# SBUF placement of the second down-projection weight ring (`wd_b`) among the expert-phase buffers of an adaLN attention plus MoE kernel

A Trainium2 kernel in raw Bass, reviewed for correctness before it was run.

## The reference

~~~python
import numpy as np
import jax
import jax.numpy as jnp
def _softmax(x, axis=-1):
    return jax.nn.softmax(x, axis=axis)
def _gelu(x):
    return jax.nn.gelu(x, approximate=True)
def _silu(x):
    return jax.nn.silu(x)
def _sigmoid(x):
    return jax.nn.sigmoid(x)
def _layernorm(x, axis=-1, eps=1e-05):
    m = jnp.mean(x, axis=axis, keepdims=True)
    v = jnp.var(x, axis=axis, keepdims=True)
    return (x - m) / jnp.sqrt(v + eps)
def _scatter_add(tgt, idx, src, axis=0):
    return tgt.at[idx].add(src)
def _segment_sum(src, seg, n):
    return jax.ops.segment_sum(src, seg, n)
kernel_name = 'mk_adaln_d1_jaxref_r8_17d791'
def setup_inputs(seed: int=0):
    np.random.seed(seed)
    _w = jnp.asarray
    def _L0_attn_setup():
        import jax, jax.numpy as jnp
        import numpy as np
        B, S, H = (2, 256, 256)
        NH, NKV, HD = (16, 8, 128)
        WINDOW = 128
        THETA = 100000.0
        def _rope(x, cos, sin):
            d2 = x.shape[-1] // 2
            x1, x2 = (x[..., :d2], x[..., d2:])
            c = cos[None, :, None, :]
            s = sin[None, :, None, :]
            return jnp.concatenate([x1 * c - x2 * s, x2 * c + x1 * s], axis=-1)
        def _causal_conv2(x, w):
            x_prev = jnp.pad(x, ((0, 0), (1, 0), (0, 0), (0, 0)))[:, :-1]
            return w[None, None, :, 0:1] * x_prev + w[None, None, :, 1:2] * x
        key = jax.random.key(seed)
        ks = jax.random.split(key, 5)
        hidden = jax.random.normal(ks[0], (B, S, H), jnp.float32)
        W_pack = jax.random.normal(ks[1], (H, NH * HD + 2 * NKV * HD), jnp.float32) * H ** (-0.5)
        W_o = jax.random.normal(ks[2], (NH * HD, H), jnp.float32) * (NH * HD) ** (-0.5)
        conv_k = jax.nn.softmax(jax.random.normal(ks[3], (NKV, 2), jnp.float32), axis=-1)
        conv_v = jax.nn.softmax(jax.random.normal(ks[4], (NKV, 2), jnp.float32), axis=-1)
        return {'hidden': hidden, 'W_pack': W_pack, 'W_o': W_o, 'conv_k': conv_k, 'conv_v': conv_v}
    _L0_attn_in = _L0_attn_setup()
    def _L0_ffn_setup():
        import jax, jax.numpy as jnp
        import numpy as np
        B, S, H = (2, 256, 256)
        E, K, F = (32, 4, 176)
        FS = 704
        EPS = 1e-06
        CAP = 128
        key = jax.random.key(seed)
        ks = jax.random.split(key, 10)
        s = 0.02
        return {'hidden_states': jax.random.normal(ks[0], (B, S, H), jnp.float32), 'w_norm': 1.0 + 0.02 * jax.random.normal(ks[1], (H,), jnp.float32), 'w_router': s * jax.random.normal(ks[2], (H, E), jnp.float32), 'w_gate': s * jax.random.normal(ks[3], (E, H, F), jnp.float32), 'w_up': s * jax.random.normal(ks[4], (E, H, F), jnp.float32), 'w_down': s * jax.random.normal(ks[5], (E, F, H), jnp.float32), 'sw_gate': s * jax.random.normal(ks[6], (H, FS), jnp.float32), 'sw_up': s * jax.random.normal(ks[7], (H, FS), jnp.float32), 'sw_down': s * jax.random.normal(ks[8], (FS, H), jnp.float32), 'w_shared_gate': s * jax.random.normal(ks[9], (H, 1), jnp.float32)}
    _L0_ffn_in = _L0_ffn_setup()
    _L0_c = _w((lambda *s: np.random.randn(*s).astype(np.float32) * 0.05)(8, 256))
    _L0_wmod = _w((lambda *s: np.random.randn(*s).astype(np.float32) * 0.05)(256, 6 * 256) * 256 ** (-0.5))
    _d = {'L0_attn_hidden': _L0_attn_in['hidden'], 'L0_attn_W_pack': _L0_attn_in['W_pack'], 'L0_attn_W_o': _L0_attn_in['W_o'], 'L0_attn_conv_k': _L0_attn_in['conv_k'], 'L0_attn_conv_v': _L0_attn_in['conv_v'], 'L0_ffn_w_norm': _L0_ffn_in['w_norm'], 'L0_ffn_w_router': _L0_ffn_in['w_router'], 'L0_ffn_w_gate': _L0_ffn_in['w_gate'], 'L0_ffn_w_up': _L0_ffn_in['w_up'], 'L0_ffn_w_down': _L0_ffn_in['w_down'], 'L0_ffn_sw_gate': _L0_ffn_in['sw_gate'], 'L0_ffn_sw_up': _L0_ffn_in['sw_up'], 'L0_ffn_sw_down': _L0_ffn_in['sw_down'], 'L0_ffn_w_shared_gate': _L0_ffn_in['w_shared_gate'], 'L0_c': _L0_c, 'L0_wmod': _L0_wmod}
    _x0 = _d['L0_attn_hidden']
    _d['L0_attn_hidden'] = jax.random.normal(jax.random.fold_in(jax.random.key(seed), 1), (8, 256, 256), dtype=_x0.dtype)
    del _x0
    return _d
def reference(L0_attn_hidden, L0_attn_W_pack, L0_attn_W_o, L0_attn_conv_k, L0_attn_conv_v, L0_ffn_w_norm, L0_ffn_w_router, L0_ffn_w_gate, L0_ffn_w_up, L0_ffn_w_down, L0_ffn_sw_gate, L0_ffn_sw_up, L0_ffn_sw_down, L0_ffn_w_shared_gate, L0_c, L0_wmod):
    def _L0_attn_ref(hidden, W_pack, W_o, conv_k, conv_v):
        import jax, jax.numpy as jnp
        import numpy as np
        B, S, H = (2, 256, 256)
        NH, NKV, HD = (16, 8, 128)
        WINDOW = 128
        THETA = 100000.0
        def _rope(x, cos, sin):
            d2 = x.shape[-1] // 2
            x1, x2 = (x[..., :d2], x[..., d2:])
            c = cos[None, :, None, :]
            s = sin[None, :, None, :]
            return jnp.concatenate([x1 * c - x2 * s, x2 * c + x1 * s], axis=-1)
        def _causal_conv2(x, w):
            x_prev = jnp.pad(x, ((0, 0), (1, 0), (0, 0), (0, 0)))[:, :-1]
            return w[None, None, :, 0:1] * x_prev + w[None, None, :, 1:2] * x
        b, s, _ = hidden.shape
        qkv = hidden @ W_pack
        q = qkv[..., :NH * HD].reshape(b, s, NH, HD)
        k = qkv[..., NH * HD:NH * HD + NKV * HD].reshape(b, s, NKV, HD)
        v = qkv[..., NH * HD + NKV * HD:].reshape(b, s, NKV, HD)
        inv_freq = 1.0 / THETA ** (jnp.arange(0, HD, 2, dtype=jnp.float32) / HD)
        freqs = jnp.outer(jnp.arange(s, dtype=jnp.float32), inv_freq)
        cos, sin = (jnp.cos(freqs), jnp.sin(freqs))
        q = _rope(q, cos, sin)
        k = _rope(k, cos, sin)
        k = _causal_conv2(k, conv_k)
        v = _causal_conv2(v, conv_v)
        group = NH // NKV
        k = jnp.repeat(k, group, axis=2)
        v = jnp.repeat(v, group, axis=2)
        scores = jnp.einsum('bqhd,bkhd->bhqk', q, k) / jnp.sqrt(jnp.float32(HD))
        i = jnp.arange(s)[:, None]
        j = jnp.arange(s)[None, :]
        mask = (j <= i) & (i - j < WINDOW)
        scores = jnp.where(mask[None, None], scores, jnp.finfo(scores.dtype).min)
        probs = jax.nn.softmax(scores, axis=-1)
        out = jnp.einsum('bhqk,bkhd->bqhd', probs, v).reshape(b, s, NH * HD)
        return out @ W_o
    def _L0_ffn_ref(hidden_states, w_norm, w_router, w_gate, w_up, w_down, sw_gate, sw_up, sw_down, w_shared_gate):
        import jax, jax.numpy as jnp
        import numpy as np
        B, S, H = (2, 256, 256)
        E, K, F = (32, 4, 176)
        FS = 704
        EPS = 1e-06
        CAP = 128
        inp = hidden_states
        xf = inp.astype(jnp.float32)
        var = jnp.mean(xf * xf, axis=-1, keepdims=True)
        x = (w_norm * (xf * jax.lax.rsqrt(var + EPS))).astype(inp.dtype)
        Bq, Sq, Hq = x.shape
        x = x.reshape(-1, Hq)
        T = Bq * Sq
        logits = x @ w_router
        probs = jax.nn.softmax(logits.astype(jnp.float32), axis=-1)
        w_topk, sel = jax.lax.top_k(probs, K)
        w_topk = w_topk.astype(x.dtype)
        flat_e = sel.reshape(-1)
        order = jnp.argsort(flat_e)
        sorted_e = flat_e[order]
        counts = jnp.zeros((E,), jnp.int32).at[flat_e].add(1)
        starts = jnp.cumsum(counts) - counts
        pos = jnp.arange(T * K) - starts[sorted_e]
        tok = order // K
        valid = pos < CAP
        dest = jnp.where(valid, pos, CAP)
        buf = jnp.zeros((E, CAP + 1, Hq), x.dtype).at[sorted_e, dest].set(x[tok])
        buf = buf[:, :CAP]
        g = jnp.einsum('ech,ehf->ecf', buf, w_gate)
        u = jnp.einsum('ech,ehf->ecf', buf, w_up)
        y = jnp.einsum('ecf,efh->ech', jax.nn.silu(g) * u, w_down)
        wv = w_topk.reshape(-1)[order] * valid.astype(x.dtype)
        gath = y[sorted_e, jnp.minimum(pos, CAP - 1)]
        out = jnp.zeros((T, Hq), x.dtype).at[tok].add(gath * wv[:, None])
        sh = jax.nn.silu(x @ sw_gate) * (x @ sw_up) @ sw_down
        sh = jax.nn.sigmoid(x @ w_shared_gate) * sh
        out = out + sh
        return inp + out.reshape(Bq, Sq, Hq)
    x = L0_attn_hidden
    mod = (_silu(L0_c) @ L0_wmod).reshape(L0_c.shape[0], 6, 1, -1)
    sa, ca, ga, sb, cb, gb = (mod[:, 0], mod[:, 1], mod[:, 2], mod[:, 3], mod[:, 4], mod[:, 5])
    ga = (2 * (ga >= 0) - 1) * jnp.maximum(jnp.abs(ga), 0.25)
    gb = (2 * (gb >= 0) - 1) * jnp.maximum(jnp.abs(gb), 0.25)
    h = _layernorm(x, axis=-1) * (1 + ca) + sa
    x = x + ga * _L0_attn_ref(h, L0_attn_W_pack, L0_attn_W_o, L0_attn_conv_k, L0_attn_conv_v)
    h = _layernorm(x, axis=-1) * (1 + cb) + sb
    x = x + gb * _L0_ffn_ref(h, L0_ffn_w_norm, L0_ffn_w_router, L0_ffn_w_gate, L0_ffn_w_up, L0_ffn_w_down, L0_ffn_sw_gate, L0_ffn_sw_up, L0_ffn_sw_down, L0_ffn_w_shared_gate)
    return x
_drawn_inputs = setup_inputs
def setup_inputs(seed=0):
    import zlib
    import numpy as np
    out = dict(_drawn_inputs(seed))
    spreads = {}
    factors = {'L0_attn_conv_k': 4.403,
     'L0_attn_conv_v': 4.121,
     'L0_ffn_w_norm': 8.0,
     'L0_ffn_w_router': 8.0,
     'L0_ffn_w_gate': 8.0,
     'L0_ffn_w_up': 8.0,
     'L0_ffn_w_down': 8.0,
     'L0_ffn_sw_gate': 8.0,
     'L0_ffn_sw_up': 8.0,
     'L0_ffn_sw_down': 8.0,
     'L0_ffn_w_shared_gate': 8.0}
    for name, (base, spread) in spreads.items():
        noise = np.random.default_rng([zlib.crc32(name.encode()), seed]).standard_normal(out[name].shape)
        drawn = base * np.exp(spread * noise) if base else spread * noise
        out[name] = jnp.asarray(drawn.astype(out[name].dtype))
    for name, factor in factors.items():
        out[name] = (out[name] * factor).astype(out[name].dtype)
    return out
~~~

## The kernel before

This version failed with a data race:

~~~text
RaceCondition: Single-core race (core 0)
WRITE(wd_b) without proper synchronization with prior op READ(xn) that updates st_scat to 640, but this WRITE only waited on st_scat >= 512. Both are SDMA packets (numbered per (queue, engine) ring, over the whole run, in the order their producers registered them): prior is packets on SWDGE queue 0 (qPoolDynamic) engines 0,1,2,3,4,5,6,7,8,9,10,11,12,13,14,15 (#39 on engine 0); current is packets on HWDGE queue of SP (qSPDynamicHW) engines 0,1,2,3,4,5,6,7,8,9,10 (#69 on engine 0): different DMA queues, and nothing but a waited semaphore orders packets across queues. Remedy: wait the earlier DMA [cut]
Prior Instruction I-2871 :  PL DMACopy out=[dt.float32@slot_rows_set:[[289, 4096], [1, 289]]] in=[dt.float32@xn_set+289:[[2312, 128], [1, 289]], dt.int32@sidx_set+7:[[16, 128], [1, 1]], R[Pool_val_4095_2869]] queue=qPoolDynamic mode=Copy oob_is_err=False cce_op=AluOpType.bypass single_packet=False ant_dge_precooked=False  update:S[st_scat]+=16
Current Instruction I-149 :  SP DMACopy out=[dt.float32@wd_b_set:[[2048, 88], [512, 2], [1, 512]]] in=[dt.float32@in_9_dram_set+360448:[[512, 88], [45056, 2], [1, 512]]] queue=qSPDynamicHW mode=Copy oob_is_err=True cce_op=AluOpType.bypass single_packet=False ant_dge_precooked=True  update:S[ld_wd4]+=16
~~~

Parts that the change does not touch are left out, as marked.

~~~python
from contextlib import ExitStack
import concourse.bass as bass
from concourse import mybir
F32 = mybir.dt.float32
F32R = mybir.dt.float32r
I32 = mybir.dt.int32
ALU = mybir.AluOpType
ACT = mybir.ActivationFunctionType
AXX = mybir.AxisListType.X
PN = 128
B, S, H = 8, 256, 256
HC = H // PN
NH, NKV, HD = 16, 8, 128
E, TOPK, F, CAP = 32, 4, 176, 128
FH = F // 2
FS = 704
FT = -(-FS // PN)
FB = (FT - 1) * PN
FR = FS - FB
NPAIR = B // 2
LAST = NPAIR - 1
TOK = 2 * S
TT = TOK // PN
GROUPS = NKV
UNITS = 4 * GROUPS
NU = UNITS * NPAIR
QKV = (NH + 2 * NKV) * HD
LN_EPS, RMS_EPS = 1e-5, 1e-6
ROPE_OF = {0: 0, 1: 1, 3: 2}
PROB_FLOOR = -87.34
SENTINEL, TAKEN = 1.0, -1000.0
SKIP = 2 * E * CAP
RING = 12
WD_A = 8
HALF = RING // 2
LCOL = 64
LEAD = 4
W_ORDER = (4, 0, 6, 1, 5, 2, 7, 3)
WC = QKV // 8
W_FREE = NU - UNITS // 2
SW_PARTS = 4
SWC = 2 * FS // SW_PARTS
NSUM = 3
ROW = H + E + 1
TOKEN = H + E
NQSW, NOT = 3, 4
def adaln_block(nc, x, w_pack, w_o, conv_k, conv_v, w_norm, w_router, w_gate, w_up, w_down, sw_gate, sw_up,
                sw_down, w_sgate, c_in, wmod, cos_t, sin_t, mask_t, ident_t, tri_t, ebase_t, out):
    ctx = ExitStack()
    with ctx:
        def sb(name, shape, dt=F32, where=ctx):
            return where.enter_context(nc.sbuf_tensor(name, shape, dt))
        def sem(name):
            return ctx.enter_context(nc.semaphore(name))
        mod_d = nc.dram_tensor("mod_rows", [B, 4 * H], F32, kind="Internal").ap()
        slots_d = nc.dram_tensor("slot_rows", [E * CAP, ROW], F32, kind="Internal").ap()
        acc_d = [nc.dram_tensor(f"expert_sum{i}", [B * S + PN, H], F32, kind="Internal").ap() for i in range(NSUM)]
        base_d = nc.dram_tensor("residual_rows", [B * S, H], F32, kind="Internal").ap()
        xnt_d = nc.dram_tensor("xn_transposed", [NPAIR, PN, 2, HC, TOK], F32, kind="Internal").ap()
        cosT = sb("cosT", [PN, S])
        sinT = sb("sinT", [PN, S])
        mask = sb("mask", [PN, 3 * PN])
        ident = sb("ident", [PN, PN])
        tri = sb("tri", [PN, PN])
        ones = sb("ones", [PN, PN])
        ebase = sb("ebase", [PN, E])
        wnorm = sb("wnorm", [PN, H])
        cwk = sb("cwk", [PN, 2 * NKV])
        cwv = sb("cwv", [PN, 2 * NKV])
        modT = sb("modT", [PN, 4, B])
        scT = sb("scT", [PN, HC, B])
        wr = sb("wr", [PN, HC, E + 2])
        wr_hi = sb("wr_hi", [PN, HC, E + 2], F32R)
        wr_lo = sb("wr_lo", [PN, HC, E + 2], F32R)
        blank = sb("blank", [PN, ROW])
        blank_no = sb("blank_no", [PN, 1], I32)
        token_no = sb("token_no", [PN, NPAIR * TT], I32)
        token = sb("token", [PN, NPAIR, TT])
        slot_id = sb("slot_id", [PN, E])
        sgate = sb("sgate", [PN, NPAIR, TT])
        carry = sb("carry", [PN, TT + 1, E])
        att = ExitStack()
        hT_hi = sb("hT_hi", [PN, 2, HC, TOK], F32R, att)
        hT_lo = sb("hT_lo", [PN, 2, HC, TOK], F32R, att)
        hst = sb("hst", [PN, HC, TOK], F32, att)
        qsw = sb("qsw", [PN, NQSW, TOK], F32, att)
        qr = sb("qr", [PN, 2, 2, TOK], F32, att)
        kr = sb("kr", [PN, TOK], F32, att)
        k0 = sb("k0", [PN, 2, S + 1], F32, att)
        v0 = sb("v0", [PN, 2, S + 1], F32, att)
        kc = sb("kc", [PN, 2, TOK], F32, att)
        vT = sb("vT", [PN, TOK], F32, att)
        vN = sb("vN", [PN, 2, TOK], F32, att)
        rows8 = ExitStack()
        c_sb = sb("c_sb", [B, H], F32, rows8)
        sc = sb("sc", [B, H], F32, rows8)
        rows8.close()
        prob = sb("prob", [PN, 2, 3 * PN], F32, att)
        pT = sb("pT", [PN, 2, 3 * PN], F32, att)
        oT = sb("oT", [PN, NOT, S], F32, att)
        wo = sb("wo", [PN, NH, H], F32, att)
        xin = sb("xin", [PN, TT, H], F32, att)
        nmax = sb("nmax", [PN, 4, 2], F32, att)
        rsum = sb("rsum", [PN, 4, 2], F32, att)
        rinv = sb("rinv", [PN, 4, 2], F32, att)
        st1 = sb("st1", [PN, TT, 6], F32, att)
        mv1 = sb("mv1", [PN, TT, 2], F32, att)
        rstd1 = sb("rstd1", [PN, 2, TT], F32, att)
        xres = sb("xres", [PN, TT, H], F32, att)
        bcm = sb("bcm", [PN, 2, 4 * H], F32, att)
        mods = ExitStack()
        wm = sb("wm", [PN, HC, 6 * H], F32, mods)
        mod = sb("mod", [B, 4 * H], F32, mods)
        gabs = sb("gabs", [B, H], F32, mods)
        gsgn = sb("gsgn", [B, H], F32, mods)
        mods.close()
        xnT_hi = sb("xnT_hi", [PN, HC, TOK], F32R, att)
        xnT_lo = sb("xnT_lo", [PN, HC, TOK], F32R, att)
        yg = sb("yg", [PN, 2, 2, H], F32, att)
        h2 = sb("h2", [PN, TT, H], F32, att)
        xn = sb("xn", [PN, 2, TT, ROW], F32, att)
        st2 = sb("st2", [PN, TT, 6], F32, att)
        mv2 = sb("mv2", [PN, TT, 2], F32, att)
        rstd2 = sb("rstd2", [PN, 2, TT], F32, att)
        rms = sb("rms", [PN, 3, TT], F32, att)
        zz = sb("zz", [PN, TT, E + TOPK], F32, att)
        top8 = sb("top8", [PN, TT, 8], F32, att)
        key8 = sb("key8", [PN, TT, 8], F32, att)
        red = sb("red", [PN, 4, TT], F32, att)
        ex = sb("ex", [PN, TT, E], F32, att)
        chosen = sb("chosen", [PN, TT, E], F32, att)
        key = sb("key", [PN, TT, E], F32, att)
        late = sb("late", [PN, TT, TOPK], F32, att)
        sidx = sb("sidx", [PN, TT * TOPK], I32, att)
        zz2 = sb("zz2", [PN, TT, E + TOPK], F32, att)
        kept = sb("kept", [PN, TT, E], F32, att)
        proj_w = ExitStack()
        w_hi, w_lo, wraw = {}, {}, {}
        for j in W_ORDER:
            w_hi[j] = sb(f"w_hi{j}", [PN, HC, WC], F32R, proj_w)
            raws = ExitStack()
            wraw[j] = sb(f"wraw{j}", [PN, HC, WC], F32, raws)
            raws.close()
            w_lo[j] = sb(f"w_lo{j}", [PN, HC, WC], F32R, proj_w)
        proj_w.close()
        exps = ExitStack()
        sw_hi = sb("sw_hi", [PN, HC, 2 * FS], F32R, exps)
        sw_stack = ExitStack()
        swraw = sb("swraw", [PN, HC, 2 * FS], F32, sw_stack)
        sw_stack.close()
        sw_lo = sb("sw_lo", [PN, HC, 2 * FS], F32R, exps)
        rings = ExitStack()
        wgu = sb("wgu", [PN, RING, 2, HC, F], F32, rings)
        wd_a = sb("wd_a", [FH, WD_A, 2, H], F32, rings)
        rings.close()
        late_sums = sb("late_sums", [PN, NPAIR - 1, NSUM, TT, H], F32, exps)
        exps.close()
        att.close()
        xs_hi = sb("xs_hi", [PN, 2, HC, TOK], F32R)
        xs_lo = sb("xs_lo", [PN, 2, HC, TOK], F32R)
        hs = sb("hs", [PN, FT, TOK])
        sg2 = sb("sg2", [PN, 2, TOK])
        swd = sb("swd", [PN, FT, H])
        shrow = sb("shrow", [PN, NPAIR * TT, H])
        sums_at = ExitStack()
        first_sums = sb("first_sums", [PN, NSUM, TT, H], F32, sums_at)
        sums_at.close()
        xe = sb("xe", [PN, RING, ROW])
        xeT = sb("xeT", [PN, 2, H])
        sgl = sb("sgl", [PN, 2, F])
        hh = sb("hh", [PN, 2, F])
        hhT = sb("hhT", [FH, 2, 2 * PN])
        ye = sb("ye", [PN, RING, H])
        slot_w = sb("slot_w", [PN, E])
        slot_token = sb("slot_token", [PN, E], I32)
        gball = sb("gball", [PN, B, H])
        fin = sb("fin", [PN, NPAIR, TT, H])
        wd_b = sb("wd_b", [FH, RING - WD_A, 2, H])
        def down_of(i, n=1):
            return wd_a[:, i:i + n, :, :] if i < WD_A else wd_b[:, i - WD_A:i - WD_A + n, :, :]
        def sums(q, i):
            return first_sums[:, i, :, :] if q == 0 else late_sums[:, q - 1, i, :, :]
        def bank(name):
            return ctx.enter_context(nc.psum_tensor(name, [PN, 512], F32))
        PJ = [bank("PJ0"), bank("PJ1")]
        U = [bank("U0"), bank("U1"), bank("U2")]
        OUT = [bank("OUT0"), bank("OUT1")]
        XB = bank("XB")
        SC = (U[0], U[1])
        PT = (U[2], OUT[0])
        YE = (OUT[1], XB)
        DN = (OUT[1], U[2])
        def xnt_bank(p, b):
            return OUT[0] if (p, b) == (LAST, 1) else XB
        GU = ((PJ[0], PJ[1]), (U[0], U[1]))
        GU_FLUSH = (U[2], XB)
        def gu_banks(q, f):
            return GU_FLUSH if (q, f) == (0, 1) else GU[f % 2]
        ld_c, ld_ident, ld_wm, ld_xin, ld_xres, ld_bcm = sem("ld_c"), sem("ld_ident"), sem("ld_wm"), sem("ld_xin"), sem("ld_xres"), sem("ld_bcm")
        ld_wmr, ld_const, ld_wr, ld_wo = sem("ld_wmr"), sem("ld_const"), sem("ld_wr"), sem("ld_wo")
        ld_w = [sem(f"ld_w{j}") for j in range(8)]
        st_mod, st_zero, st_base, st_xnt, st_scat = sem("st_mod"), sem("st_zero"), sem("st_base"), sem("st_xnt"), sem("st_scat")
        silu_done, sct_ps, sct_done, mod_ps, rows_done, mod_done, modt_ps, modt_done = (
            sem(n) for n in ("silu_done", "sct_ps", "sct_done", "mod_ps", "rows_done", "mod_done", "modt_ps", "modt_done"))
        w_hi_done, w_lo_done, wr_hi_done, wr_lo_done, fills = (
            sem(n) for n in ("w_hi_done", "w_lo_done", "wr_hi_done", "wr_lo_done", "fills"))
        dve_own, act_own, pool_own = sem("dve_own"), sem("act_own"), sem("pool_own")
        var1, rstd1_done, xhat_done, ht_ps, ht_used, h_hi_done, h_lo_done = (
            sem(n) for n in ("var1", "rstd1_done", "xhat_done", "ht_ps", "ht_used", "h_hi_done", "h_lo_done"))
        pj_ps, pj_act, pj_dve, t2_done, rope_done, k0_done, kc_done, vt_ps, vn_done = (
            sem(n) for n in ("pj_ps", "pj_act", "pj_dve", "t2_done", "rope_done", "k0_done", "kc_done", "vt_ps", "vn_done"))
        sc_ps, sneg_done, exp_done, rinv_done, norm_done, pt_ps, pt_done, pv_ps, ot_done = (
            sem(n) for n in ("sc_ps", "sneg_done", "exp_done", "rinv_done", "norm_done", "pt_ps", "pt_done", "pv_ps", "ot_done"))
        y_ps, yg_done, x1_done, var2, rstd2_done, h2_done, rms_done, xn_done, base_done = (
            sem(n) for n in ("y_ps", "yg_done", "x1_done", "var2", "rstd2_done", "h2_done", "rms_done", "xn_done", "base_done"))
        xnt_ps, xnt_hi_done, xnt_lo_done, lg_ps, z_done, ex_done, chosen_done, pos_ps, pos_used, route_done, probs_done, carried = (
            sem(n) for n in ("xnt_ps", "xnt_hi_done", "xnt_lo_done", "lg_ps", "z_done", "ex_done", "chosen_done", "pos_ps", "pos_used", "route_done", "probs_done", "carried"))
        ld_gu = [sem(f"ld_gu{i}") for i in range(HALF)]
        ld_wd = [sem(f"ld_wd{i}") for i in range(HALF)]
        ld_xe = [sem(f"ld_xe{i}") for i in range(HALF)]
        xe_ps, xe_done, told, gu_ps, sgl_done, hh_done, hh_ps, hht_done, ye_ps, ye_done = (
            sem(n) for n in ("xe_ps", "xe_done", "told", "gu_ps", "sgl_done", "hh_done", "hh_ps", "hht_done", "ye_ps", "ye_done"))
        ld_sw, ld_swd, ld_gb = sem("ld_sw"), sem("ld_swd"), sem("ld_gb")
        ld_xs = [sem("ld_xs0"), sem("ld_xs1")]
        ld_bas = [sem(f"ld_bas{q}") for q in range(NPAIR)]
        ld_sums = [sem(f"ld_sums{q}") for q in range(NPAIR)]
        st_acc = [sem(f"st_acc{i}") for i in range(NSUM)]
        st_accz = sem("st_accz")
        gated, based = sem("gated"), sem("based")
        st_out = [sem("st_out0"), sem("st_out1")]
        fin_done = [sem(f"fin_done{q}") for q in range(NPAIR)]
        sw_hi_done, sw_lo_done, sh_ps, sg2_done, hs_done, dn_ps, shrow_done = (
            sem(n) for n in ("sw_hi_done", "sw_lo_done", "sh_ps", "sg2_done", "hs_done", "dn_ps", "shrow_done"))
        class Chain:
            def __init__(self, eng, own):
                self.eng, self.own, self.n = eng, own, 0
            def __call__(self, ins):
                ins.then_inc(self.own, 1)
                self.n += 1
                self.eng.wait_ge(self.own, self.n)
        W_FIRST = 3
        W_STEPS = (0, 3, 5, 8, 13)
        MOD_STEPS = (14, 17)
        def head_of(l):
            g = l // 4
            return (NH + g, 2 * g, NH + NKV + g, 2 * g + 1)[l % 4]
        def w_chunks(l):
            return W_ORDER.index(head_of(l) * HD // WC) + 1
        def x_pair(p):
            return x[bass.ds(p * TOK, TOK), :].rearrange("(t p) h -> p t h", p=PN)
        def rows(ap, row):
            return ap[bass.ds(row, PN), :]
        def both(ap):
            return ap.unsqueeze(1).broadcast_to([PN, 2, S])
        def pair3(ap):
            return ap.rearrange("p (b s) -> p b s", b=2)
        def rope_number(m):
            return 3 * (m // 4) + ROPE_OF[m % 4]
        def rope_buffer(m):
            g, r = m // 4, m % 4
            return kr[:, :] if r == 0 else qr[:, 0 if r == 1 else 1, g % 2, :]
        def later(n):
            return not isinstance(n, int) or n > 0
        def post_step(n):
            p, l = divmod(n, UNITS)
            return p - 1, l
        def next_step(n):
            p, l = divmod(n, UNITS)
            return p + 1, l
        STEPS = range(-LEAD, NU + 3)
        block = ctx.enter_context(nc.Block())
        @block.sync
        def _(sp):
            sp.dma_start(c_sb[:, :], c_in).then_inc(ld_c, 16)
            sp.dma_start(ident[:, :], ident_t).then_inc(ld_ident, 16)
            sp.dma_start(xin[:, :, :], x_pair(0)).then_inc(ld_xin, 16)
            wm_src = wmod.rearrange("(c p) n -> p c n", p=PN)
            sp.dma_start(wm[:, :, 0:2 * H], wm_src[:, :, 0:2 * H]).then_inc(ld_wm, 16)
            def w_load(j):
                sp.dma_start(wraw[j][:, :, :],
                             w_pack.rearrange("(c p) n -> p c n", p=PN)[:, :, j * WC:(j + 1) * WC]).then_inc(ld_w[j], 16)
            for j in W_ORDER[:W_FIRST]:
                w_load(j)
            for j in W_ORDER[W_FIRST:]:
                w_load(j)
            sp.dma_start(wo[:, :, :], w_o.rearrange("(n p) h -> p n h", p=PN)).then_inc(ld_wo, 16)
            sp.dma_start(wm[:, :, 2 * H:6 * H], wm_src[:, :, 2 * H:6 * H]).then_inc(ld_wmr, 16)
            def next_x(p):
                sp.wait_ge(ht_ps, HC * p)
                sp.dma_start(xin[:, :, :], x_pair(p)).then_inc(ld_xin, 16)
            next_x(1)
            sp.wait_ge(fills, 4)
            sp.dma_start(wr[:, :, 0:E], w_router.rearrange("(c p) e -> p c e", p=PN)).then_inc(ld_wr, 16)
            sp.dma_start(wr[:, :, E:E + 1], w_sgate.rearrange("(c p) e -> p c e", p=PN), allow_slow_non_contiguous=True).then_inc(ld_wr, 16)
            sp.wait_ge(fills, 9)
            sp.dma_start(slots_d.rearrange("(s e) h -> s e h", e=E), blank[:, :].unsqueeze(1).broadcast_to([PN, E, ROW])).then_inc(st_zero, 16)
            sp.wait_ge(mod_done, 1)
            sp.dma_start(mod_d, mod[:, :]).then_inc(st_mod, 16)
            sp.wait_ge(st_mod, 16)
            def pair_loads(p):
                if p > 0:
                    sp.wait_ge(base_done, 2 * p)
                for b in range(2):
                    sp.dma_start(bcm[:, b, :], mod_d[2 * p + b:2 * p + b + 1, :].rearrange("a n -> (a n)")
                                 .partition_broadcast(PN)).then_inc(ld_bcm, 16)
                sp.dma_start(xres[:, :, :], x_pair(p)).then_inc(ld_xres, 16)
            def pair_stores(p):
                sp.wait_ge(base_done, 2 * p + 2)
                sp.dma_start(base_d[bass.ds(p * TOK, TOK), :].rearrange("(t p) h -> p t h", p=PN), h2[:, :, :]).then_inc(st_base, 16)
                sp.wait_ge(xnt_hi_done, 2 * p + 2)
                sp.wait_ge(xnt_lo_done, 2 * p + 2)
                for part, src in ((0, xnT_hi), (1, xnT_lo)):
                    sp.dma_start(xnt_d[p, :, part, :, :], src[:, :, :].bitcast(F32)).then_inc(st_xnt, 16)
            pair_loads(0)
            for d in acc_d:
                sp.dma_start(d.rearrange("(a p) h -> p a h", p=PN),
                             blank[:, 0:H].unsqueeze(1).broadcast_to([PN, B * S // PN + 1, H])).then_inc(st_accz, 16)
            for p in range(NPAIR - 1):
                if p + 2 < NPAIR:
                    next_x(p + 2)
                if p == NPAIR - 2:
                    sp.wait_ge(pj_ps, W_FREE)
                    for at, tail, src in ((0, 2 * FB + FR, sw_gate), (FB, 2 * FB, sw_up)):
                        cols = src.rearrange("(c p) f -> p c f", p=PN)
                        sp.dma_start(swraw[:, :, at:at + FB], cols[:, :, 0:FB]).then_inc(ld_sw, 16)
                        sp.dma_start(swraw[:, :, tail:tail + FR], cols[:, :, FB:FS]).then_inc(ld_sw, 16)
                pair_stores(p)
                pair_loads(p + 1)
            def shared_inputs(q):
                for dst, part in ((xs_hi, 0), (xs_lo, 1)):
                    sp.dma_start(dst[:, q % 2, :, :].bitcast(F32), xnt_d[q, :, part, :, :]).then_inc(ld_xs[q % 2], 16)
            sp.wait_ge(pj_ps, NU)
            sp.wait_ge(st_xnt, 32 * 2)
            shared_inputs(0)
            shared_inputs(1)
            def gate_up_weights(e, i):
                two = slice(2 * i, 2 * i + 2)
                for g, src in enumerate((w_gate, w_up)):
                    sp.dma_start(wgu[:, two, g, :, :].rearrange("p e c f -> p e (c f)"),
                                 src[bass.ds(e, 2), :, :].rearrange("a (p c) f -> p a (c f)", p=PN)).then_inc(ld_gu[i], 16)
            def down_weights(e, i):
                two = slice(2 * i, 2 * i + 2)
                sp.dma_start(down_of(2 * i, 2).rearrange("p e c h -> p e (c h)"),
                             w_down[bass.ds(e, 2), :, :].rearrange("a (p c) h -> p a (c h)", p=FH)).then_inc(ld_wd[i], 16)
            sp.wait_ge(y_ps, 2 * NPAIR)
            sp.dma_start(swd[:, 0:FT - 1, :], sw_down[0:(FT - 1) * PN, :].rearrange("(t p) h -> p t h", p=PN)).then_inc(ld_swd, 16)
            sp.dma_start(swd[0:FS - (FT - 1) * PN, FT - 1, :], sw_down[(FT - 1) * PN:FS, :]).then_inc(ld_swd, 16)
            for i in range(HALF):
                sp.wait_ge(sh_ps, min(i + 2, FT))
                gate_up_weights(2 * i, i)
                down_weights(2 * i, i)
            pair_stores(LAST)
            sp.wait_ge(sh_ps, FT)
            shared_inputs(2)
            def slot_rows(e, i):
                sp.dma_start(xe[:, 2 * i:2 * i + 2, :], slots_d.rearrange("(s e) h -> s e h", e=E)[:, e:e + 2, :]).then_inc(ld_xe[i], 16)
            def residual(q):
                sp.dma_start(fin[:, q, :, :], base_d[q * TOK:(q + 1) * TOK, :].rearrange("(t p) h -> p t h", p=PN)).then_inc(ld_bas[q], 16)
            sp.wait_ge(st_base, 16 * NPAIR)
            sp.wait_ge(st_xnt, 32 * NPAIR)
            sp.wait_ge(lg_ps, NPAIR)
            sp.dma_start(gball[:, :, :], mod_d[:, 3 * H:4 * H].partition_broadcast(PN)).then_inc(ld_gb, 16)
            for q in range(NPAIR):
                residual(q)
            sp.wait_ge(st_scat, 16 * NPAIR * TT * TOPK)
            for i in range(HALF):
                slot_rows(2 * i, i)
            sp.wait_ge(sh_ps, 2 * FT)
            shared_inputs(3)
            for e in range(RING, E, 2):
                i = (e // 2) % HALF
                sp.wait_ge(gu_ps, e + 2 - RING)
                gate_up_weights(e, i)
                sp.wait_ge(ye_ps, e + 2 - RING)
                down_weights(e, i)
            for i in range(NSUM):
                sp.wait_ge(st_acc[i], 16 * len(range(i, E, NSUM)))
            for q in (0, LAST, 1, 2):
# ... lines 379 to 386 left out
        def _(act):
# ... lines 388 to 553 left out
            def expert_slot(n):
# ... lines 555 to 559 left out
                if 0 <= n - 2 < E:
                    act.wait_ge(hh_ps, n - 1)
                    if n - 2 >= 2:
                        act.wait_ge(ye_ps, n - 3)
                    act.activation(hhT[:, (n - 2) % 2, :], PT[(n - 2) % 2][0:FH, 0:2 * PN], ACT.Copy).then_inc(hht_done, 1)
                if n % 2 == 1 and n - 1 + RING < E:
                    e = n - 1 + RING
                    i = (e // 2) % HALF
                    act.wait_ge(xe_ps, e + 2 - RING)
                    act.wait_ge(told, (e - RING) // 2 + 1)
                    act.dma_start(xe[:, 2 * i:2 * i + 2, :], slots_d.rearrange("(s e) h -> s e h", e=E)[:, e:e + 2, :]).then_inc(ld_xe[i], 16)
            silu_of(0, 0)
# ... lines 572 to 601 left out
        def _(pool):
# ... lines 603 to 643 left out
            FIRST_SCATTER = 26
            SCATTERS = {}
# ... lines 646 to 685 left out
            PRODUCT = {4: 1, 6: 2, 7: 3, 9: 4, 10: 5, 12: 6}
            TILE = {2: 0, 13: 1, 15: 2}
# ... lines 688 to 693 left out
            def add_rows(e):
# ... lines 695 to 697 left out
                pool.indirect_dma_start(out=acc_d[e % NSUM], out_offset=bass.IndirectOffsetOnAxis(ap=slot_token[:, e:e + 1], axis=0),
                                        in_=ye[:, e % RING, :], in_offset=None, bounds_check=B * S + PN - 1,
                                        oob_is_err=True, compute_op=ALU.add).then_inc(st_acc[e % NSUM], 16)
            def gate_of(q):
# ... lines 702 to 735 left out
        def _(dve):
# ... lines 737 to 1017 left out
            def expert_slot(n):
                if n < E:
# ... lines 1020 to 1023 left out
                    if n % 2 == 0:
                        i = n % RING
                        flat = xe[:, :, :].rearrange("p i r -> p (i r)")
                        at = i * ROW + H + n
                        dve.wait_ge(ld_xe[i // 2], 16 * (n // RING + 1))
                        dve.tensor_copy(slot_w[:, n:n + 2], flat[:, at:at + ROW + 2:ROW + 1])
                        dve.tensor_copy(slot_token[:, n:n + 2], xe[:, i:i + 2, TOKEN]).then_inc(told, 1)
# ... lines 1031 to 1036 left out
                if 0 <= n - 3 < E:
                    e = n - 3
                    dve.wait_ge(ye_ps, e + 1)
                    dve.wait_ge(told, e // 2 + 1)
                    if e >= RING:
                        dve.wait_ge(st_acc[(e - RING) % NSUM], 16 * ((e - RING) // NSUM + 1))
                    dve.tensor_scalar(ye[:, e % RING, :], YE[e % 2][:, 0:H], slot_w[:, e:e + 1], None, ALU.mult).then_inc(ye_done, 1)
            def combine(q, step):
                a = sums(q, 0)
# ... lines 1046 to 1089 left out
        def _(pe):
# ... lines 1091 to 1301 left out
            def expert_slot(n):
                if n < E:
                    if n % 2 == 0:
                        pe.wait_ge(ld_xe[(n // 2) % HALF], 16 * (n // RING + 1))
                    if n >= 2:
                        pe.wait_ge(xe_done, n - 1)
                    for c in range(HC):
                        last = pe.transpose(PJ[n % 2][:, c * PN:(c + 1) * PN], xe[:, n % RING, c:H:HC], ident[:, :])
                    last.then_inc(xe_ps, 1)
                if 0 <= n - 1 < E:
                    e, i = n - 1, (n - 1) % RING
                    pe.wait_ge(xe_done, e + 1)
                    if e % 2 == 0:
                        pe.wait_ge(ld_gu[i // 2], 32 * (e // RING + 1))
                    if e >= 2:
                        pe.wait_ge(hh_done, e - 1)
# ... lines 1318 to 1321 left out
                if 0 <= n - 2 < E:
# ... lines 1323 to 1326 left out
                    for c in range(2):
                        last = pe.transpose(PT[e % 2][0:FH, c * PN:(c + 1) * PN], hh[:, e % 2, c:F:2], ident[:, :])
                    last.then_inc(hh_ps, 1)
                if 0 <= n - 3 < E:
                    e, i = n - 3, (n - 3) % RING
                    pe.wait_ge(hht_done, e + 1)
                    if e % 2 == 0:
                        pe.wait_ge(ld_wd[i // 2], 16 * (e // RING + 1))
                    if e >= 2:
                        pe.wait_ge(ye_done, e - 1)
# ... lines 1337 to 1372 left out
_INS = ['L0_attn_hidden', 'L0_attn_W_pack', 'L0_attn_W_o', 'L0_attn_conv_k', 'L0_attn_conv_v', 'L0_ffn_w_norm',
        'L0_ffn_w_router', 'L0_ffn_w_gate', 'L0_ffn_w_up', 'L0_ffn_w_down', 'L0_ffn_sw_gate', 'L0_ffn_sw_up',
        'L0_ffn_sw_down', 'L0_ffn_w_shared_gate', 'L0_c', 'L0_wmod']
_OUTS = [((B, S, H), 'float32')]
def _constants():
# ... lines 1378 to 1385 left out
    return [_np.concatenate([cos, cos], axis=0), _np.concatenate([-sin, sin], axis=0),
            _np.where(allowed, f(0.0), f(-3.0e38)).astype(f), _np.eye(PN, dtype=f), (i < j).astype(f),
            _np.tile((_np.arange(E) * CAP + 1).astype(f), (PN, 1))]
def kernel(**inputs):
# ... lines 1390 to 1396 left out
    for n, a in enumerate(host):
# ... lines 1398 to 1401 left out
        args.append(nc.dram_tensor(name, a.shape, _mybir.dt.from_np(a.dtype), kind="ExternalInput").ap())
    out = nc.dram_tensor("out_0_dram", (B * S, H), _mybir.dt.float32, kind="ExternalOutput").ap()
# ... lines 1404 to 1407 left out
~~~

## The change

The expert phase reuses the SBUF that the attention phase occupied, through a stack of allocations that is closed and opened again. The change allocates `wd_b`, the down-projection weights of ring slots 8 to 11, directly after `swd`. Its early prefetch then lands on attention buffers that are finished once the last output projection is done, and no longer on the rows that the expert scatter still reads. Sizes, instructions and semaphores stay as they were.

~~~diff
--- before.py
+++ after.py
@@ -160,8 +160,9 @@
         xs_lo = sb("xs_lo", [PN, 2, HC, TOK], F32R)
         hs = sb("hs", [PN, FT, TOK])
         sg2 = sb("sg2", [PN, 2, TOK])
         swd = sb("swd", [PN, FT, H])
+        wd_b = sb("wd_b", [FH, RING - WD_A, 2, H])
         shrow = sb("shrow", [PN, NPAIR * TT, H])
         sums_at = ExitStack()
         first_sums = sb("first_sums", [PN, NSUM, TT, H], F32, sums_at)
         sums_at.close()
@@ -174,9 +175,8 @@
         slot_w = sb("slot_w", [PN, E])
         slot_token = sb("slot_token", [PN, E], I32)
         gball = sb("gball", [PN, B, H])
         fin = sb("fin", [PN, NPAIR, TT, H])
-        wd_b = sb("wd_b", [FH, RING - WD_A, 2, H])
         def down_of(i, n=1):
             return wd_a[:, i:i + n, :, :] if i < WD_A else wd_b[:, i - WD_A:i - WD_A + n, :, :]
         def sums(q, i):
             return first_sums[:, i, :, :] if q == 0 else late_sums[:, q - 1, i, :, :]
~~~

## The check

The check is the build for the chip, then a run in the instruction-level simulator with its race detector on. The run must end, and the outputs must be finite and agree with the reference within bounds. The ways it can end:

A. it passes
B. a data race: two accesses to the same memory (SBUF, PSUM or DRAM) that nothing orders, a PSUM bank conflict among them
C. a semaphore race: a wait that different increments can meet, or an increment or clear that is not ordered with a wait and can change what the wait sees
D. deadlock or hang: instructions wait on each other for ever, whether the build finds the cycle, the simulator stops, or the run times out
E. NaN or inf turns up in an output or on the way
F. wrong values: finite, but they differ from the reference by more than the check allows
G. a read of memory that was never written or still holds another tile's data, or an access out of bounds
H. the build refuses the kernel: no space, an operand or instruction that the hardware rules do not allow, or a check of the builder such as low-precision accumulation
I. the chip stops the program with an error

## The review, before the run

The diff changes no instruction, only addresses. The check is therefore which old bytes each expert-phase tensor now covers, and whether its first write is ordered after their last use.

**Layout.** Offsets are bytes per partition from the start of `att`, with each tensor padded to 32 bytes. The earlier race report supports the padding. The old `wd_b` starts at 113216 and `xn` at 110912, a difference of 2304, so `wd_b` clips the last 8 bytes of row tile 1 (1156 to 2312). That is the tile in the report (`xn_set+289`).

Attention side:
- `k0` 36864, `v0` 38944, `kc` 41024, `vT` 45120, `vN` 47168
- `prob` 51264, `pT` 54336, `oT` 57408, `wo` 61504, `xin` 77888
- `xres` 82240, `bcm` 86336, `xnT_hi` 94528, `xnT_lo` 98624, `yg` 102720, `h2` 106816
- `xn` 110912–120160, with buffer 1 from 115536
- `st2`, `mv2`, `rstd2`, `rms`, `zz`, `top8`, `key8`, `red` up to 121280, then `ex`

Expert side after the change:
- `wd_b` 38912–47104, `shrow` 47104–63488, `xe` 63488–77376
- `xeT` 77376, `sgl` 79424, `hh` 80832, `hhT` 82240
- `ye` 84288–96576, `slot_w` and `slot_token` to 96832
- `gball` 96832–105024, `fin` 105024–121408

Every tensor after `wd_b` moved up by 8192 bytes.

**Found safe.**
- `wd_b` covers the tail of `k0`, then `v0`, `kc` and most of `vT`. SP loads it after `sp.wait_ge(y_ps, 2 * NPAIR)`, when attention is finished.
- `shrow` covers `vN`, `prob`, `pT`, `oT` and the head of `wo`. It is written after the shared down product, which should follow the last output projection on PE.
- `xe` lies over `wo` and is loaded after the full `st_scat` wait.
- `xeT`, `sgl`, `hh`, `hhT`, `ye`, `slot_w` and `slot_token` are written only behind `ld_xe`, hence behind `st_xnt` and `st_scat` too.
- `gball` covers the tail of `xnT_hi`, `xnT_lo` and part of `yg`. The waits on `st_xnt` and `lg_ps` cover the `xnT` reads.
- Space: the peak is in `att` and does not change. Shapes, dtypes and increment counts are untouched.

**Least trusted: `fin`.** It used to end at 113216, inside `xn` buffer 0. It now ends at 121408, exactly where the old `wd_b` ended. Each `fin[q]` is 4096 bytes:
- `fin[1]` 109120–113216: `h2`, then `xn` buffer 0 tiles 0 and 1
- `fin[2]` 113216–117312: the rest of `xn` buffer 0, then buffer 1 tile 0 and part of tile 1
- `fin[3]` 117312–121408: the rest of buffer 1, all the small tensors through `red`, and the head of `ex`

The writer is `residual(q)` on SP. It follows `sp.wait_ge(st_base, 16 * NPAIR)`, `sp.wait_ge(st_xnt, 32 * NPAIR)` and `sp.wait_ge(lg_ps, NPAIR)`. The full `sp.wait_ge(st_scat, 16 * NPAIR * TT * TOPK)` (1024) stands after the loop over `residual(q)`.

Pair 3 keeps its rows in `xn` buffer 1, and its 16 scatters raise `st_scat` from 768 to 1024. They need pair 3's routing, which starts from the logits that `lg_ps` = 4 announces. So none of SP's earlier waits can imply that those scatters finished. `st_base` and `st_xnt` come from stores of `h2` and `xnT`, and `sh_ps` from shared products.

`fin[2]` and `fin[3]` therefore overwrite rows that the Pool-queue scatters still have to read. `fin[3]` also overwrites `zz`, `top8` and `key8` while pair 3 is being routed. The Trainium skill's DMA page says only a waited completion semaphore orders one DMA against another; different queues give no order.

`fin[1]` has the same question against pair 2's scatters (up to 768). The old report shows SP knew only 512 at the `wd_b` load.

The conflict with `xn` has moved from `wd_b` to `fin`. The residual loads would have to follow the `st_scat` wait, or `fin` would have to stay below `xn`. Corrupted rows could also give wrong values, but the detector should stop the run first.

Chances: A 4%, B 90%, C 1%, D 1%, E 1%, F 1%, G 1%, H 1%, I 0%.

Forecast: B

## The result

The version failed with a data race.

~~~text
RaceCondition: Single-core race (core 0)
WRITE(fin) without proper synchronization with prior op READ(xn) that updates st_scat to 576, but this WRITE only waited on st_scat >= 512. Both are SDMA packets (numbered per (queue, engine) ring, over the whole run, in the order their producers registered them): prior is packets on SWDGE queue 0 (qPoolDynamic) engines 0,1,2,3,4,5,6,7,8,9,10,11,12,13,14,15 (#35 on engine 0); current is packets on HWDGE queue of SP (qSPDynamicHW) engines 0,1,2,3,4,5,6,7,8,9,10,11,12,13,14,15 (#80 on engine 0): different DMA queues, and nothing but a waited semaphore orders packets across queues. Remedy: wait t [cut]
Prior Instruction I-2855 :  PL DMACopy out=[dt.float32@slot_rows_set:[[289, 4096], [1, 289]]] in=[dt.float32@xn_set:[[2312, 128], [1, 289]], dt.int32@sidx_set+3:[[16, 128], [1, 1]], R[Pool_val_4095_2853]] queue=qPoolDynamic mode=Copy oob_is_err=False cce_op=AluOpType.bypass single_packet=False ant_dge_precooked=False  update:S[st_scat]+=16
Current Instruction I-168 :  SP DMACopy out=[dt.float32@fin_set+1024:[[4096, 128], [256, 4], [1, 256]]] in=[dt.float32@residual_rows_set+131072:[[256, 128], [32768, 4], [1, 256]]] queue=qSPDynamicHW mode=Copy oob_is_err=True cce_op=AluOpType.bypass single_packet=False ant_dge_precooked=True  update:S[ld_bas1]+=16
~~~

## The repair

A later version passed the same check. Against the failing version:

~~~diff
--- before.py
+++ after.py
@@ -157,31 +157,31 @@
         exps.close()
         att.close()
         xs_hi = sb("xs_hi", [PN, 2, HC, TOK], F32R)
         xs_lo = sb("xs_lo", [PN, 2, HC, TOK], F32R)
         hs = sb("hs", [PN, FT, TOK])
         sg2 = sb("sg2", [PN, 2, TOK])
         swd = sb("swd", [PN, FT, H])
         wd_b = sb("wd_b", [FH, RING - WD_A, 2, H])
         shrow = sb("shrow", [PN, NPAIR * TT, H])
+        gball = sb("gball", [PN, B, H])
+        fin = sb("fin", [PN, NPAIR, TT, H])
         sums_at = ExitStack()
         first_sums = sb("first_sums", [PN, NSUM, TT, H], F32, sums_at)
         sums_at.close()
         xe = sb("xe", [PN, RING, ROW])
         xeT = sb("xeT", [PN, 2, H])
         sgl = sb("sgl", [PN, 2, F])
         hh = sb("hh", [PN, 2, F])
         hhT = sb("hhT", [FH, 2, 2 * PN])
         ye = sb("ye", [PN, RING, H])
         slot_w = sb("slot_w", [PN, E])
         slot_token = sb("slot_token", [PN, E], I32)
-        gball = sb("gball", [PN, B, H])
-        fin = sb("fin", [PN, NPAIR, TT, H])
         def down_of(i, n=1):
             return wd_a[:, i:i + n, :, :] if i < WD_A else wd_b[:, i - WD_A:i - WD_A + n, :, :]
         def sums(q, i):
             return first_sums[:, i, :, :] if q == 0 else late_sums[:, q - 1, i, :, :]
         def bank(name):
             return ctx.enter_context(nc.psum_tensor(name, [PN, 512], F32))
         PJ = [bank("PJ0"), bank("PJ1")]
         U = [bank("U0"), bank("U1"), bank("U2")]
         OUT = [bank("OUT0"), bank("OUT1")]
~~~

## Which parts matter

Each of these was run through the same check:

- only the part of the repair at lines 166 to 166 (from `sums_at = ExitStack()`) of the failing version: was refused by the build ("ValueError: Tensor name 'gball' already used (TensorDebugInfo(tensor_name='gball', format='NHC', shape=VecI64([128, 8, 256]))) /   line 1406, in kernel: adaln_block(nc, *args, out) /   line 179, in adaln_block: gball = sb("gball", [PN, B, H])")

## Why

The change frees `wd_b` from the attention phase's row buffer and pushes more of `fin` onto it. No tensor's size and no wait changed, only addresses.

**The addresses.** Offsets are bytes per partition from the start of `att`, with 32-byte padding. `xn` spans 110912–120160. Inserting `wd_b` (8192 bytes) after `swd` moves every later tensor up, so `fin` moves from 96832–113216 to 105024–121408. Each pair's part of `fin` is 4096 bytes, so `fin[1]` is 109120–113216. Tile 0 of `xn` buffer 0 is 110912–112068, wholly inside it.

**The order of events.** On SP the code runs:

- `sp.wait_ge(st_base, 16 * NPAIR)`, `sp.wait_ge(st_xnt, 32 * NPAIR)` and `sp.wait_ge(lg_ps, NPAIR)`
- the `gball` load
- `for q in range(NPAIR): residual(q)`
- only then `sp.wait_ge(st_scat, 16 * NPAIR * TT * TOPK)`

The scatters run on the Pool queue. Each reads one row tile of `xn` and raises `st_scat` by 16, so a pair makes 16 scatters and 256 counts.

`fin_set+1024` is one pair's `TT * H` elements in, and the update is `ld_bas1`, so the writer is `residual(1)`. The earlier access reads `xn_set` at offset 0 with `sidx_set+3` and brings `st_scat` to 576. That is the 36th scatter: 32 for pairs 0 and 1, then pair 2's fourth, which is tile 0 with its fourth expert. SP was known to have passed only 512, all of pairs 0 and 1. Nothing SP waits on before `residual` implies that pair 2's or pair 3's scatters have read their rows. `residual(0)` writes 105024–109120, below `xn`, so `residual(1)` is the first load to collide.

**An older overlap.** In the version before, `fin[3]` already lay at 109120–113216, over tiles 0 and 1 of buffer 0, loaded in the same place in SP's program. The `wd_b` load stands earlier in SP's program and was the race reported. That the old `fin` alone would have failed is not run.

**The repair.** It moves `gball` and `fin` to directly after `shrow`: `gball` becomes 63488–71680 and `fin` 71680–88064. Together they now cover most of `wo`, `xin`, `xres`, small statistics and the head of `bcm`, and end well below `xn`. `ye` takes 108864–121152 over `xn`, with `slot_w` and `slot_token` above it. In the printed lines DVE writes these only after `ld_xe` or `told`. The first slot-row loads are issued after the full `st_scat` wait, so every scatter has finished by then. This cures the race: no early write touches `xn` any more.

All four changed lines are one move. The run with only the added lines was refused because the name `gball` was used twice. It shows that the additions need the deletions and says nothing about the race. By arithmetic, moving either tensor alone to that place would have left an early write on `xn`:

- With only `gball` moved, `fin` still ends at 121408.
- With only `fin` moved, `gball` would sit at 113216–121408 over `xn`, also loaded before the `st_scat` wait.

Neither was run. Keeping the layout and placing the residual loop after the `st_scat` wait would order these loads too, at the price of a later prefetch; not run.

**Not settled.** The lines from which SP inherits the 512 are left out. Why the report names the tile's fourth scatter rather than its first is not shown.

## On a chip

Yes, it could: the Trainium skill's page "DMA: Bandwidth & Descriptors" says only a waited completion semaphore orders one DMA behind another, so residual rows could overwrite `xn` before a scatter reads it. Wrong activations, router weights or token numbers would then go to `slot_rows`. Nothing printed would flag that write itself; a spoiled token number that is out of range would meet `oob_is_err=True` later, in `add_rows`. How often the timing would expose it is not shown.

## The review in hindsight

The forecast was right. The deciding step was computing that `fin` "now ends at 121408", setting `fin[1]` to `fin[3]` against `xn`, and seeing that the `st_scat` wait "stands after the loop over `residual(q)`". It also named the cure later used, that "`fin` would have to stay below `xn`".

Two points were weaker. It built its main case on pair 3 with `fin[2]` and `fin[3]` and left `fin[1]` as "the same question against pair 2's scatters". That was the pair reported. Taking the loads in SP's order would have put `fin[1]` first, since `residual(0)` ends at 109120 and `residual(1)` already covers tiles 0 and 1 of `xn` buffer 0, all but the last 8 bytes.

It also wrote "The conflict with `xn` has moved from `wd_b` to `fin`". Its own figure, that `fin` "used to end at 113216, inside `xn` buffer 0", shows that the old `fin[3]` overlapped `xn` as well, and SP's unchanged code loaded it at the same place. The overlap grew; it was not new.

## What to carry to other kernels

When one tensor is moved in a hand-laid SBUF stack, recompute the range of every tensor that shifts with it, and check each against the old owner's last accesses, reads and writes, DMAs included. A tensor loaded ahead of a wait must not lie over bytes that only that wait protects; give those bytes to tensors whose first write, on whichever engine or queue, is ordered after it. A race report names one pair of accesses, so list every early write over the same bytes before choosing the repair.
